# A change to a kernel

A Trainium2 kernel in raw Bass. Each change is traced through the code before it is run; then its result is given, and at the end why.

## The inputs

From the reference program:

~~~python
kernel_name = 'mk_early_fusion_d1_tok_img1024_r4_fcc297'
~~~

The reference program's inputs, by name, type and shape:

~~~text
x: float32 [32, 96, 96, 3]
txt: float32 [32, 77, 256]
L0_tok_W: float32 [256, 768]
L0_tok_b: float32 [256]
L0_attn_Wq: float32 [256, 256]
L0_attn_Wk: float32 [256, 256]
L0_attn_Wv: float32 [256, 256]
L0_attn_Wo: float32 [256, 256]
L0_ffn_phi_w: float32 [2048, 256]
L0_ffn_phi_b: float32 [2048]
L0_ffn_expert_w: float32 [64, 256, 256]
L0_ffn_expert_b: float32 [64, 256]
~~~

## The kernel

This version passes the check below. Parts that the changes do not touch are left out, as marked.

~~~python
import numpy as np
import concourse.bass as bass
from concourse import mybir
from contextlib import ExitStack
F32 = mybir.dt.float32
F32R = mybir.dt.float32r
ALU = mybir.AluOpType
ACT = mybir.ActivationFunctionType
AX_X = mybir.AxisListType.X
BATCH, PATCHES, WORDS, C = 32, 36, 77, 256
T = PATCHES + WORDS
TOKENS = BATCH * T
PDIM = 16 * 16 * 3
KP = PDIM // 128
KC = C // 128
HEADS, DH = 16, 16
EXPERTS, SLOTS = 64, 32
E = EXPERTS * SLOTS
EB = E // 128
EPB = 128 // SLOTS
# ... lines 21 to 24 left out
FULL_TILES = TOKENS // 128
SHORT = TOKENS - FULL_TILES * 128
TILES = FULL_TILES + 1
COMBINE_RING = 4
TG = 4
class Count:
    def __init__(self, k, per, rest):
        self.k, self.per, self.rest = k, per, rest
# ... lines 33 to 40 left out
def val(n):
    return n if isinstance(n, int) else n.k * n.per + n.rest
def head_of(g, j):
    return 8 * (g // 2) + 2 * j + g % 2
def embed(nc, ctx, lasting, patches, wt, bias_row, emb, loads, identity, ident):
    tiles = BATCH * PATCHES // 128
    BANKS = 4
    turn = {-4: range(0, 1), -3: range(1, 3), -2: range(3, 6), -1: range(6, tiles), 0: range(0)}
    sb = lambda name, shape, dt=F32: ctx.enter_context(nc.sbuf_tensor(f"embed_{name}", shape, dt, side="right"))
    sem = lambda name: lasting.enter_context(nc.semaphore(f"embed_{name}"))
# ... lines 51 to 61 left out
    ident_in = sem("ident_in")
# ... lines 63 to 65 left out
    emb_out = [sem("emb_out0"), sem("emb_out1"), sem("emb_out2")]
    def sync(sp, b):
        if b == -4:
            for i in range(2):
                part = slice(i * KP // 2, (i + 1) * KP // 2)
# ... lines 71 to 135 left out
def attend(nc, ctx, lasting, embedded, emb_out, begun, ident_in, first_tile, emb, txt, rope_cos, rope_sin, identity, ident, wqk, wv, wo, phi, slot_bias, phi_parts, h2):
# ... lines 137 to 139 left out
    sb = lambda name, shape, dt=F32: ctx.enter_context(nc.sbuf_tensor(f"attend_{name}", shape, dt))
    pb = lambda name, shape: ctx.enter_context(nc.psum_tensor(f"attend_{name}", shape, F32))
    sem = lambda name: lasting.enter_context(nc.semaphore(f"attend_{name}"))
# ... lines 143 to 147 left out
    stats, mv, rstd = sb("stats", [T, 6]), sb("mv", [T, 2]), sb("rstd", [T, 1])
    power, eps = sb("power", [T, 1]), sb("eps", [T, 1])
    xn = [sb(f"xn{i}", [T, C]) for i in range(2)]
    xt_hi = [sb(f"xt_hi{i}", [128, KC, T], F32R) for i in range(2)]
    xt_lo = [sb(f"xt_lo{i}", [128, KC, T], F32R) for i in range(2)]
# ... lines 153 to 165 left out
    phi_raw, phi_drop = sb("phi_raw", [128, KC, E]), sb("phi_drop", [128, E])
    PIECES = 4
# ... lines 168 to 178 left out
    HALF = GROUPS // 2
    tables_in = sem("tables_in")
    phi_in, phi_sub_ok, phi_hi_ok, phi_lo_ok = sem("phi_in"), sem("phi_sub_ok"), sem("phi_hi_ok"), sem("phi_lo_ok")
    h_ld = [sem("h_ld0"), sem("h_ld1")]
    hr_ld = [sem("hr_ld0"), sem("hr_ld1")]
    h2_out = [sem("h2_out0"), sem("h2_out1")]
    consts, values_clear, pads_ok, stack_clear = sem("consts"), sem("values_clear"), sem("pads_ok"), sem("stack_clear")
    stats_ok, mv_ok, xn_ok = sem("stats_ok"), sem("mv_ok"), sem("xn_ok")
    var_ok, rstd_ok = sem("var_ok"), sem("rstd_ok")
    xt_ps_ok, xt_hi_ok, xt_lo_ok = sem("xt_ps_ok"), sem("xt_hi_ok"), sem("xt_lo_ok")
# ... lines 189 to 191 left out
    score_ok, max_ok, qmax_ps_ok, qmax_ok = sem("score_ok"), sem("max_ok"), sem("qmax_ps_ok"), sem("qmax_ok")
# ... lines 193 to 195 left out
    wo_ok, h2_ok = sem("wo_ok"), sem("h2_ok")
# ... lines 197 to 199 left out
    def steps(eng, step, enter, follow, last=BATCH + 2):
        def straight(b):
            step(b, lambda n: (b + n) // 2, b % 2, [0 <= b + n < BATCH for n in (3, 2, 1, 0, -1, -2)])
        for b in range(-3, 5):
            if b <= 0:
                enter(eng, b)
            straight(b)
        with eng.Fori(0, (BATCH - 8) // 2) as k:
            for c in (5, 6):
                step(Count(k, 2, c), lambda n, c=c: Count(k, 1, (c + n) // 2), c % 2, [True] * 6)
        for b in range(BATCH - 3, last):
            straight(b)
            follow(eng, b)
    def sync(sp, follow):
# ... lines 214 to 217 left out
        def step(b, half, par, flags):
            normalises, projects, turns, scores, finishes, adds = flags
            if normalises and (not isinstance(b, int) or b + 5 < BATCH):
                sp.wait_ge(xn_ok, val(b + 4))
                load(h_in, h_ld, b + 5, 1 - par)
            if adds:
                sp.wait_ge(h2_ok, val(b - 1))
                sp.dma_start(h2[bass.ds(val((b - 2) * T), T), :], h_out[par][:]).then_inc(h2_out[par], 16)
            if scores:
                load(h_res, hr_ld, b, par)
# ... lines 228 to 249 left out
    def vector(dve, follow, rest):
# ... lines 251 to 266 left out
        def add(b, half, par, turns):
            dve.wait_ge(wo_ok, val(b - 1))
            dve.wait_ge(v_ok, val(b + 2) if turns else BATCH)
            dve.wait_ge(hr_ld[par], val(32 * (half(-2) + 1)))
            if not isinstance(b, int) or b >= 4:
                dve.wait_ge(h2_out[par], val(16 * half(-2)))
            nc.vector.tensor_tensor(h_out[par][:], wo_ps, h_res[par][:], ALU.add).then_inc(h2_ok, 1)
        def low(b, normalises):
            dve.wait_ge(ont_hi_ok, val(b))
            dve.wait_ge(xt_hi_ok, val(b + 4) if normalises else BATCH)
            nc.vector.tensor_tensor(ont_lo[:], ont_ps, ont_hi[:].bitcast(F32), ALU.subtract).then_inc(ont_lo_ok, 1)
        def step(b, half, par, flags):
# ... lines 279 to 299 left out
            if projects:
# ... lines 301 to 306 left out
                for e in range(2):
                    last = nc.vector.tensor_tensor(
# ... lines 309 to 325 left out
    def gpsimd(pool, follow):
# ... lines 327 to 333 left out
        def step(b, half, par, flags):
            normalises, projects, turns, scores, finishes, adds = flags
            if normalises:
                pool.wait_ge(mv_ok, val(b + 4))
                nc.gpsimd.tensor_tensor(mv[:, 1:2], mv[:, 1:2], eps[:], ALU.add).then_inc(var_ok, 1)
                pool.wait_ge(var_ok, val(b + 4))
                nc.gpsimd.tensor_tensor(rstd[:], mv[:, 1:2], power[:], ALU.pow).then_inc(rstd_ok, 1)
            if projects:
                pool.wait_ge(rope_ok, val(b + 3))
                if scores:
                    pool.wait_ge(qmax_ps_ok, val(b + 1))
                by_parity = lambda t, s: t[:, HEADS * s:HEADS * (s + 1)].rearrange("p (a j e) d -> p a j e d", j=GH, e=2)
                for s in range(2):
                    for e in range(2):
                        dst = stack[par][:, s].rearrange("p (a e j) r -> p a e j r", e=2, j=GH)[:, :, e, :, 0:DH]
                        nc.gpsimd.tensor_tensor(dst, by_parity(rope_a, s)[:, :, :, e], by_parity(rope_b, s)[:, :, :, e],
                                                ALU.add).then_inc(stack_ok, 1)
            if isinstance(b, int) and 0 <= b < PIECES:
                pool.wait_ge(phi_in, 80)
                i = b
                rows = slice(0, 128 if i < PIECES // KC else 127)
                part = slice(i * KC * E // PIECES % E, i * KC * E // PIECES % E + KC * E // PIECES)
                nc.gpsimd.tensor_tensor(piece(phi_raw, i)[rows], piece(phi_raw, i)[rows], phi_drop[rows, part],
                                        ALU.subtract).then_inc(phi_sub_ok, 1)
            if isinstance(b, int) and 1 <= b <= PIECES:
                i = b - 1
                pool.wait_ge(phi_hi_ok, i + 1)
                nc.gpsimd.tensor_tensor(piece(phi_lo, i), piece(phi_raw, i), piece(phi_hi, i).bitcast(F32),
                                        ALU.subtract).then_inc(phi_lo_ok, 1)
        e_gpsimd(pool, -4)
        steps(pool, step, e_gpsimd, follow)
    def scalar(act, follow, rest):
# ... lines 366 to 372 left out
        def exp_half(b, i):
            act.wait_ge(shifted_ok, val(b + 1))
            wait_for(act, pv_ok, b)
            part = slice(HALF * i, HALF * (i + 1))
# ... lines 377 to 387 left out
        def step(b, half, par, flags):
# ... lines 389 to 426 left out
    def tensor(pe, follow, ahead, rest):
# ... lines 428 to 475 left out
        def step(b, half, par, flags):
# ... lines 477 to 517 left out
            if normalises:
                pe.wait_ge(xn_ok, val(b + 4))
                wait_for(pe, h2_ok, b - 1)
                wait_for(pe, v_ok, b + 2)
                for k in range(KC):
                    last = nc.tensor.transpose(xt_ps[:, k, :], xn[1 - par][:, 128 * k:128 * k + 128], ident[0:T, 0:T])
                last.then_inc(xt_ps_ok, 1)
            if scores:
                if turns:
                    pe.wait_ge(k_ok, val(b + 2))
                pe.wait_ge(v_ok, val(b + 1))
                for g in range(GROUPS):
                    pe.wait_ge(exp_ok, val(2 * b + g // HALF + 1))
                    last = weigh_values(par, g)
                last.then_inc(pv_ok, 1)
# ... lines 533 to 540 stand in the diff
    sb = lambda name, shape, dt=F32: ctx.enter_context(nc.sbuf_tensor(f"slots_{name}", shape, dt))
    pb = lambda name, shape: ctx.enter_context(nc.psum_tensor(f"slots_{name}", shape, F32))
    sem = lambda name: ctx.enter_context(nc.semaphore(f"slots_{name}"))
    RING = 2 * TG
    NB = 4
    XB = EXPERTS // NB
    UNITS = EB // 2
    PER = UNITS // TG
    CT_STORES = 2 * EPB
    LAST = TILES - 1
    bank = lambda c: slice(c * XB, (c + 1) * XB)
    shalf = lambda i: slice(i * SLOTS // 2, (i + 1) * SLOTS // 2)
    nhalf = lambda i: slice(i * EXPERTS // 2, (i + 1) * EXPERTS // 2)
# ... lines 554 to 558 left out
    behind = [sb(f"disp{i}", [128, EXPERTS, SLOTS]) for i in range(TG + 1, RING)]
    with ExitStack() as first:
        group = [first.enter_context(nc.sbuf_tensor(f"slots_disp{i}", [128, EXPERTS, SLOTS], F32)) for i in range(TG, 0, -1)]
    hi, lo = [[sb(f"{part}{i}", [128, EB, 128], F32R) for i in range(2)] for part in ("hi", "lo")]
    ct = [sb(f"ct{i}", [128, EB, 128]) for i in range(2)]
    disp = [sb("disp0", [128, EXPERTS, SLOTS]), *group[::-1], *behind]
    h_t = [sb(f"h_t{i}", [128, C]) for i in range(2)]
    xn = [sb(f"xn{i}", [128, C + 1]) for i in range(2)]
    x = [sb(f"x{i}", [128, C]) for i in range(RING)]
# ... lines 568 to 573 stand in the diff
    e_stats, e_mv, e_rstd = sb("e_stats", [128, EB, 6]), sb("e_mv", [128, EB, 2]), sb("e_rstd", [128, EB])
    e_power = sb("e_power", [128, EB])
    part_sum = [sb(f"part_sum{i}", [128, 2, C]) for i in range(2)]
    logits = pb("logits", [128, EXPERTS, SLOTS])
    p_turn = [pb(f"p_turn{i}", [128, 4, 128]) for i in range(2)]
    p_sum = [pb(f"p_sum{i}", [128, 2, C]) for i in range(2)]
    w = w_slots + [disp[i][:].rearrange("p n s -> p (n s)").rearrange("p (j k c) -> p j k c", j=EPB, k=KC)
                   for i in (5, 6, 7, 0)]
    WRING = len(w)
    xst = [t[:, 0:C].rearrange("p (k c) -> p k c", k=KC) for t in xn]
    y = [t[:] for t in h_t]
    flat = logits[:].rearrange("p n s -> p (n s)")
    p_t = [flat[:, 512 * i:512 * i + 256].rearrange("p (k c) -> p k c", k=KC) for i in range(2)]
    p_y = [flat[:, 512 * (2 + i):512 * (2 + i) + C] for i in range(2)]
    as_weights = lambda t: t.rearrange("p (b c) -> p b c", c=128)
    raw = ([as_weights(comb[i][:].rearrange("p s n -> p (s n)")) for i in (1, 0)] + [ct[i][:] for i in (1, 0)])
# ... lines 590 to 595 stand in the diff
    xt_ps_ok, xt_hi_ok, xt_lo_ok = sem("xt_ps_ok"), sem("xt_hi_ok"), sem("xt_lo_ok")
    logit_ok, dmax_ok, dsub_ok, cmax_ok, csub_ok = sem("logit_ok"), sem("dmax_ok"), sem("dsub_ok"), sem("cmax_ok"), sem("csub_ok")
    dexp_ok, cexp_ok, dsum_ok, csum_ok = sem("dexp_ok"), sem("cexp_ok"), sem("dsum_ok"), sem("csum_ok")
    drec_ok, crec_ok, disp_ok, comb_ok = sem("drec_ok"), sem("crec_ok"), sem("disp_ok"), sem("comb_ok")
    kept_ok, copied_ok = sem("kept_ok"), sem("copied_ok")
    ct_ps_ok, ct_ok, sum_ok, acc_ok = sem("ct_ps_ok"), sem("ct_ok"), sem("sum_ok"), sem("acc_ok")
# ... lines 602 to 607 left out
    hi_ok, lo_ok, mm_ok, half_ok, o_ok = sem("hi_ok"), sem("lo_ok"), sem("mm_ok"), sem("half_ok"), sem("o_ok")
    st = [sem("st0"), sem("st1")]
    static = lambda t: isinstance(t, int)
    rows_of = lambda t: SHORT if static(t) and t == 0 else 128
    first_row = lambda t: 0 if static(t) and t == 0 else t * 128 - (128 - SHORT)
# ... lines 613 to 620 stand in the diff
                step(Count(k, RING, c), lambda n, c=c: Count(k, TG, (c + n) // 2), c)
        for t in range(LAST - RING + 1, LAST + 1):
            step(t, lambda n: (t + n) // 2, t)
    def lead(eng, b, start, begin):
        if b == start:
            eng.wait_ge(phi_lo_ok, pieces)
            begin()
    def turns(eng, step):
# ... lines 629 to 642 left out
    def own_sums(t):
        return static(t) and t == LAST
    def summed_before(t, c):
        return 2 * t - 2 - 2 * ((c - 1) % TG)
    FINAL = PER * LAST
    def sync(sp, attend):
        def load(t, par):
            sp.dma_start(h_t[par][0:rows_of(t)], h2[bass.ds(val(first_row(t)), rows_of(t)), :]).then_inc(h_ld[par], 16)
        def begin():
# ... lines 652 to 657 stand in the diff
            sp.wait_ge(ct_ok, val(4 * (t + 1)))
            to = ct_dram[bass.ds(val(t * 128), 128), :, 0:rows].rearrange("(j b h) i w -> h j i b w", j=EPB, h=2)
            for h in range(2):
                for j in range(EPB):
                    start = 64 * h + j
                    sp.dma_start(to[h, j], ct[par][start:start + 4 * EB - 3:4, :, 0:rows]).then_inc(ct_st[par], 16)
        def load_expert(i):
            if i >= WRING:
                sp.wait_ge(y_ps_ok, i - WRING + 1)
            sp.dma_start(w[i % WRING], wexp[i]).then_inc(w_in[i % WRING], 16)
        def load_weights(n, c, rows):
            t = 0 if static(n) and n == FULL_TILES else n + 1
            sp.dma_start(raw[c][:, :, 0:rows], ct_dram[bass.ds(val(t * 128), 128), :, 0:rows]).then_inc(w_ld[c], 16)
# ... lines 671 to 673 left out
        def step(t, half, c):
            if static(t) and t < -1:
                return
            if not static(t) or t + 3 < TILES:
                sp.wait_ge(x_ok, val(t + 2))
                load(t + 3, (c + 3) % 2)
            if static(t) and t == LAST:
                sp.wait_ge(logit_ok, NB * TILES)
                for i in range(2 * KC):
                    load_expert(i)
                sp.wait_ge(sum_ok, FINAL)
                for i in range(2 * KC, WRING):
                    load_expert(i)
            if not static(t) or t >= 1:
                store(t - 1, (c + 1) % 2)
# ... lines 689 to 719 left out
    def vector(dve, attend):
# ... lines 721 to 726 left out
        def norm(n, par, rows, half):
            dve.wait_ge(h_ld[par], val(16 * (half + 1)))
            nc.vector.bn_stats(stats[0:rows], h_t[par][0:rows]).then_inc(stats_ok, 1)
            dve.drain()
            nc.vector.bn_aggr(mv[0:rows], stats[0:rows]).then_inc(mv_ok, 1)
        def norm_end(n, par, rows):
            dve.wait_ge(rstd_ok, val(n + 1))
            wait_for(dve, kept_ok, n - 1)
            wait_for(dve, xt_ps_ok, n - 1)
            nc.vector.tensor_scalar(xn[par][0:rows, 0:C], h_t[par][0:rows], mv[0:rows, 0:1], rstd[0:rows],
                                    ALU.subtract, ALU.mult).then_inc(x_ok, 1)
        def keep_sum(s, u):
            part = xacc[:, 2 * u:2 * u + 2, :]
# ... lines 740 to 742 left out
            nc.vector.tensor_tensor(part, p_sum[u % 2][:], part, ALU.add).then_inc(acc_ok, 1)
        def combine_sum(n, par, rows):
            dve.wait_ge(cexp_ok, val(2 * (n + 1)))
            wait_for(dve, comb_ok, n)
            nc.vector.reduce_sum(csum[0:rows, 0], comb[par % 2][0:rows], AX_X).then_inc(csum_ok, 1)
            dve.wait_ge(csum_ok, val(n + 1))
            nc.vector.reciprocal(csum[0:rows, 1], csum[0:rows, 0]).then_inc(crec_ok, 1)
        def dispatch_in(t, c, rows, b):
            dve.wait_ge(logit_ok, val(NB * t + b + 1))
            nc.vector.reduce_max(dmax[0:rows, bank(b)], logits[0:rows, bank(b), :], AX_X).then_inc(dmax_ok, 1)
            dve.wait_ge(dmax_ok, val(NB * t + b + 1))
            if b == 0 and (not static(t) or t >= RING):
                dve.wait_ge(sum_ok, val(summed_before(t, c)))
# ... lines 756 to 765 stand in the diff
            nc.vector.reduce_max(cmax[0:rows], comb[c % 2][0:rows], AX_X).then_inc(cmax_ok, 1)
        def dispatch_sum(t, c, rows):
            dve.wait_ge(dexp_ok, val(2 * (t + 1)))
            wait_for(dve, disp_ok, t)
# ... lines 770 to 783 stand in the diff
                norm(t + 2, c % 2, rows_of(t + 2), half(2))
            if static(t) and t == LAST:
                dve.wait_ge(disp_ok, LAST)
                for i in range(2):
                    dve.wait_ge(dexp_ok, 2 * LAST + i + 1)
                    nc.vector.reduce_sum(dsum[:, 0, nhalf(i)], disp[c % RING][:, nhalf(i), :], AX_X).then_inc(dsum_ok, 1)
                    dve.wait_ge(dsum_ok, LAST + i + 1)
                    nc.vector.reciprocal(dsum[:, 1, nhalf(i)], dsum[:, 0, nhalf(i)]).then_inc(drec_ok, 1)
                keep_sum(*sums(t, c)[0])
            combine_max(t, c, rows)
            if ahead:
                norm_end(t + 2, c % 2, rows_of(t + 2))
            if static(t) and t == LAST:
                keep_sum(*sums(t, c)[1])
                return
            dispatch_sum(t, c, rows)
            for s, u in sums(t, c) if own_sums(t) else []:
                keep_sum(s, u)
# ... lines 802 to 830 stand in the diff
            part = xacc[:, 2 * u:2 * u + 2, :]
            dve.wait_ge(sum_ok, FINAL + u + 1)
            dve.wait_ge(add_ok, min(FINAL - UNITS + u + 1, FINAL - 2))
            nc.vector.tensor_tensor(part, p_sum[u % 2][:], part, ALU.add).then_inc(last_ok, 1)
            dve.wait_ge(last_ok, u + 1)
            nc.vector.tensor_scalar(part, part, CLIP_LO, CLIP_HI, ALU.max, ALU.min).then_inc(clip_ok, 1)
# ... lines 837 to 885 left out
    def gpsimd(pool, attend):
# ... lines 887 to 889 left out
        def add_sum(s, u):
            pool.wait_ge(acc_ok, val(s + 1))
            pool.wait_ge(add_ok, val(s - UNITS + 1))
            part = xacc[:, 2 * u:2 * u + 2, :]
            nc.gpsimd.tensor_tensor(part, part, part_sum[u % 2][:], ALU.add).then_inc(add_ok, 1)
        def step(t, half, c):
            live, nxt, ahead = flags(t)
            rows = rows_of(t)
            units = [] if own_sums(t) or static(t) and t <= TG else sums(t, c)
            if ahead:
                arows = rows_of(t + 2)
                pool.wait_ge(mv_ok, val(t + 3))
                nc.gpsimd.tensor_tensor(mv[0:arows, 1:2], mv[0:arows, 1:2], eps[0:arows], ALU.add).then_inc(var_ok, 1)
                pool.wait_ge(var_ok, val(t + 3))
                nc.gpsimd.tensor_tensor(rstd[0:arows], mv[0:arows, 1:2], power[0:arows], ALU.pow).then_inc(rstd_ok, 1)
            if units:
                add_sum(*units[0])
            last = static(t) and t == LAST
            if last:
                for i in range(2):
                    pool.wait_ge(drec_ok, LAST + i + 1)
# ... lines 911 to 917 stand in the diff
                    nc.gpsimd.tensor_tensor(m, m, cmax[0:rows, shalf(i)].unsqueeze(2).broadcast_to([rows, SLOTS // 2, EXPERTS]),
                                            ALU.subtract).then_inc(csub_ok, 1)
                if not last:
                    pool.wait_ge(drec_ok, val(t + 1))
                    d = disp[c % RING][0:rows]
                    nc.gpsimd.tensor_tensor(d, d, dsum[0:rows, 1].unsqueeze(2).broadcast_to([rows, EXPERTS, SLOTS]),
                                            ALU.mult).then_inc(disp_ok, 1)
                if units:
                    add_sum(*units[1])
                pool.wait_ge(crec_ok, val(t + 1))
                m = comb[c % 2][0:rows]
                nc.gpsimd.tensor_tensor(m, m, csum[0:rows, 1].unsqueeze(2).broadcast_to([rows, SLOTS, EXPERTS]),
                                        ALU.mult).then_inc(comb_ok, 1)
# ... lines 931 to 937 left out
        def deviation(u):
            part = slice(2 * u, 2 * u + 2)
# ... lines 940 to 943 left out
        def low_part(i):
            pool.wait_ge(y_hi_ok, i + 1)
            nc.gpsimd.tensor_tensor(y_lo[:, i], y[i % 2], y_hi[:, i].bitcast(F32), ALU.subtract).then_inc(y_lo_ok, 1)
# ... lines 947 to 953 left out
        def send(n, turn, c, rows):
            t = 0 if static(n) and n == FULL_TILES else n + 1
            pool.wait_ge(o_ok, val(n + 1))
            pool.dma_start(out[bass.ds(val(first_row(t)), rows), :], o[c % 2][0:rows]).then_inc(st[c % 2], 16)
        turns(pool, send)
# ... lines 959 to 965 stand in the diff
            nc.scalar.activation(ct[par][:, 4 * q:4 * q + 4, 0:rows_of(t)], p_turn[q % 2][:, :, 0:rows_of(t)],
                                 ACT.Copy).then_inc(ct_ok, 1)
        def keep_sum(s, u):
            act.wait_ge(sum_ok, val(s + 1))
            if static(s) and s < UNITS:
                if s == 0:
                    for i in range(2):
                        act.wait_ge(h2_out[i], 16 * (BATCH // 2))
                nc.scalar.activation(xacc[:, 2 * u:2 * u + 2, :], p_sum[u % 2][:], ACT.Copy).then_inc(acc_ok, 1)
                return
            act.wait_ge(add_ok, val(s - 1))
            nc.scalar.activation(part_sum[u % 2][:], p_sum[u % 2][:], ACT.Copy).then_inc(acc_ok, 1)
        def step(t, half, c):
            live, nxt, ahead = flags(t)
            rows, nrows = rows_of(t), rows_of(t + 1)
# ... lines 981 to 983 left out
            def exp_half(buf, cut, before, per, done, i):
                act.wait_ge(before, val(2 * per * t + per * (i + 1)))
                part = buf[0:rows, cut(i), :]
# ... lines 987 to 1012 left out
            if weights:
                keep_quarter(t - 1, (c + 1) % 2, half(-1), 0)
                keep_quarter(t - 1, (c + 1) % 2, half(-1), 1)
                if units and not filling:
                    keep_sum(*units[1])
            for i in range(2):
                if live and not filling:
                    exp_half(comb[c % 2], shalf, csub_ok, 1, cexp_ok, i)
                if weights:
                    keep_quarter(t - 1, (c + 1) % 2, half(-1), 2 + i)
# ... lines 1023 to 1050 stand in the diff
            act.wait_ge(norm_ok, 2 * u + 2)
            part = xacc[:, 2 * u:2 * u + 2, :]
            nc.scalar.activation(part, part, ACT.Tanh).then_inc(tanh_ok, 1)
        def keep_turned(i):
            act.wait_ge(t_ps_ok, i + 1)
            wait_for(act, y_ps_ok, i - 1)
            nc.scalar.activation(xst[i % 2], p_t[i % 2], ACT.Copy).then_inc(t_ok, 1)
        def high_part(i):
            act.wait_ge(y_ok, i + 1)
            nc.scalar.activation(y_hi[:, i], y[i % 2], ACT.Copy).then_inc(y_hi_ok, 1)
# ... lines 1061 to 1090 left out
    def tensor(pe, attend):
        def turn_x(t, c, nrows):
            pe.wait_ge(x_ok, val(t + 2))
            if static(t) and t == -1:
                pe.wait_ge(qmax_ok, BATCH)
            wait_for(pe, ct_ok, 4 * (t - 2) + 3)
            for k in range(KC):
# ... lines 1098 to 1109 stand in the diff
                last = nc.tensor.transpose(p_turn[q % 2][:, i, 0:rows], weights[:, 128 * e:128 * e + 128],
                                           ident[0:rows, 0:rows])
            last.then_inc(ct_ps_ok, 1)
        def add_products(u, tiles, newest):
            for i in range(2):
                e = 2 * u + i
# ... lines 1116 to 1124 stand in the diff
                group = (c - 1) // TG
                tiles = [(0, SHORT)] if c <= TG else [(d % RING, 128) for d in range(TG * group - TG + 1, TG * group + 1)]
                done = t - (c - 1) % TG
                if u == 0 and c > TG:
                    pe.wait_ge(disp_ok, val(done - 1))
                pe.wait_ge(kept_ok, val(done))
# ... lines 1131 to 1139 stand in the diff
                for i, (a, wt) in enumerate(((xt_hi, phi_hi), (xt_hi, phi_lo), (xt_lo, phi_hi))):
                    for k in range(KC):
                        last = nc.tensor.matmul(out_b, a[:, k, 0:nrows], wt[:, k, cols], start=i == 0 and k == 0,
                                                stop=i == 2 and k == KC - 1)
                last.then_inc(logit_ok, 1)
        def step(t, half, c):
            live, nxt, ahead = flags(t)
            nrows = rows_of(t + 1)
            if nxt:
                turn_x(t, c, nrows)
            early = static(t) and t <= TG
            if nxt and early:
                multiply_logits(t, nrows, range(NB))
            multiply_group(t, c)
            woven = nxt and not early
            if not static(t) or t >= 1:
                turn_weights(t - 1, c + 1, 0)
                turn_weights(t - 1, c + 1, 1)
                for q in (2, 3):
                    if woven:
                        multiply_logits(t, nrows, [q - 2])
# ... lines 1161 to 1178 stand in the diff
            pe.wait_ge(disp_ok, TILES - 1)
            pe.wait_ge(kept_ok, TILES)
            if u < 2:
                pe.wait_ge(acc_ok, FINAL + u - 1)
            else:
                pe.wait_ge(last_ok, u - 1)
            add_products(u, last_group, TILES + (u >= UNITS // 2)).then_inc(sum_ok, 1)
        def turn(i):
            pe.wait_ge(tanh_ok, i // 2 + 1)
            if i < 2:
                pe.wait_ge(copied_ok, NB * TILES)
# ... lines 1190 to 1241 left out
def program(nc, patches, txt, wt, tok_b, wqk, wv, wo, phi, phi_b, wexp, ebias, rope_cos, rope_sin, identity, out):
    emb = nc.dram_tensor("emb", (BATCH * PATCHES, C), F32, kind="Internal").ap()
    h2 = nc.dram_tensor("h2", (TOKENS, C), F32, kind="Internal").ap()
    ct = nc.dram_tensor("combine_t", (TILES * 128, EB, 128), F32, kind="Internal").ap()
    def parts(ctx, name, shape):
        return [ctx.enter_context(nc.sbuf_tensor(f"{name}_{part}", shape, F32R)) for part in ("hi", "lo")]
    with (nc.sbuf_tensor("ident", [128, 128], F32) as ident, ExitStack() as whole):
        with ExitStack() as shared:
            phi_parts = parts(shared, "phi", [128, KC, E])
        w_slots = [whole.enter_context(nc.sbuf_tensor(f"expert_w{i}", [128, EPB, KC, C], F32))[:] for i in range(2 * KC)]
        with ExitStack() as first:
            wqk_parts = parts(first, "wqk", [128, KC, 2 * C])
            wv_parts = parts(first, "wv", [128, KC, C])
# ... lines 1255 to 1264 stand in the diff
            @block.sync
            def _(sp):
                s_sync(sp, a_sync)
            @block.vector
            def _(dve):
                s_vector(dve, a_vector)
            @block.gpsimd
# ... lines 1272 to 1279 left out
def kernel(x, txt, L0_tok_W, L0_tok_b, L0_attn_Wq, L0_attn_Wk, L0_attn_Wv, L0_attn_Wo, L0_ffn_phi_w, L0_ffn_phi_b,
# ... lines 1281 to 1284 left out
    x, txt = np.asarray(x), np.asarray(txt)
    patches = x.reshape(BATCH, 6, 16, 6, 16, 3).transpose(0, 1, 3, 2, 4, 5).reshape(-1, 128, KP, 128).transpose(0, 3, 2, 1)
    def lead(w, k):
        w = np.asarray(w)
        return w.reshape(w.shape[0], k, 128).transpose(2, 1, 0)
    order = [head_of(g, j) for g in range(GROUPS) for j in range(GH)]
    wo = np.asarray(L0_attn_Wo).reshape(C, HEADS, DH)[:, order, :].reshape(C, C)
    wexp = np.asarray(L0_ffn_expert_w).reshape(EB, EPB, KC, 128, C).transpose(0, 3, 1, 2, 4)
    ebias = np.asarray(L0_ffn_expert_b).reshape(EB, EPB, C).transpose(1, 0, 2)
# ... lines 1294 to 1311 left out
~~~

## The check

Each version is built for the chip and then run in the instruction-level simulator with its race detector on. The run must end, and the outputs must be finite and agree with the reference within bounds. A version can fail by a data race, a semaphore race, a deadlock, NaN or inf, wrong values, a read of memory that it has not written, or a refusal by the build. The simulator fills memory that was never written with NaN and refuses most reads of bytes that still belong to an earlier tile.

## Change 1, to the kernel above

~~~diff
--- before.py
+++ after.py
@@ -533,8 +533,8 @@
         e_tensor(pe, -4)
         steps(pe, step, e_tensor, follow, BATCH)
         rest(lambda: turn_values(BATCH, False), lambda b: project_out(b + 2), lambda: turn_back(BATCH, False))
-    return (sync, vector, gpsimd, scalar, tensor), (phi_lo_ok, PIECES), (qmax_ok, h2_ok, h2_out)
-def slots(nc, ctx, h2, phi, ident, ct_dram, ebias, wexp, w_slots, out, weights_split, attended):
+    return (sync, vector, gpsimd, scalar, tensor), (phi_lo_ok, PIECES), (qmax_ok, h2_ok, h2_out), phi_raw
+def slots(nc, ctx, h2, phi, phi_raw, ident, ct_dram, ebias, wexp, w_slots, out, weights_split, attended):
     phi_hi, phi_lo = phi
     phi_lo_ok, pieces = weights_split
     qmax_ok, h2_ok, h2_out = attended
@@ -568,6 +568,7 @@
     stats, mv, rstd, power = sb("stats", [128, 6]), sb("mv", [128, 2]), sb("rstd", [128, 1]), sb("power", [128, 1])
     eps = sb("eps", [128, 1])
     xt_hi, xt_lo = sb("xt_hi", [128, KC, 128], F32R), sb("xt_lo", [128, KC, 128], F32R)
+    short_x = sb("short_x", [128, KC, SHORT])
     dmax, cmax = sb("dmax", [128, EXPERTS]), sb("cmax", [128, SLOTS])
     dsum, csum = sb("dsum", [128, 2, EXPERTS]), sb("csum", [128, 2, SLOTS])
     comb = [sb(f"comb{i}", [128, SLOTS, EXPERTS]) for i in range(2)]
@@ -590,6 +591,9 @@
     h_res = [x[i] for i in (5, 6, 7, 0)]
     o = [sb(f"o{i}", [128, C]) for i in range(2)]
     p_o = [p_turn[i][:].rearrange("p b c -> p (b c)") for i in range(2)]
+    QUARTERS = 128 // SHORT
+    short_disp, short_comb = disp[0][:, 0:EXPERTS // QUARTERS, :], comb[0][:, 0:SLOTS // QUARTERS, :]
+    short_in = sem("short_in")
     consts = sem("consts")
     h_ld, ct_st = [sem("h_ld0"), sem("h_ld1")], [sem("ct_st0"), sem("ct_st1")]
     stats_ok, mv_ok, var_ok, rstd_ok, x_ok = sem("stats_ok"), sem("mv_ok"), sem("var_ok"), sem("rstd_ok"), sem("x_ok")
@@ -613,8 +617,8 @@
     def wait_for(eng, which, n):
         if not static(n) or n > 0:
             eng.wait_ge(which, val(n))
-    def steps(eng, step):
-        for t in range(1, TG + 1):
+    def steps(eng, step, first=1):
+        for t in range(first, TG + 1):
             step(t, lambda n: (t + n) // 2, t)
         with eng.Fori(0, (LAST - TG) // RING - 1) as k:
             for c in range(TG + 1, TG + 1 + RING):
@@ -652,6 +656,8 @@
             for i in range(2):
                 sp.wait_ge(h2_out[i], 32)
             load(0, 0)
+            for q in range(1, QUARTERS):
+                sp.dma_start(h_t[0][SHORT * q:SHORT * (q + 1)], h2[0:SHORT, :]).then_inc(short_in, 16)
             load(1, 1)
         def store(t, par):
             rows = rows_of(t)
@@ -756,10 +762,9 @@
             nc.vector.tensor_tensor(disp[c % RING][0:rows, bank(b), :], logits[0:rows, bank(b), :],
                                     dmax[0:rows, bank(b)].unsqueeze(2).broadcast_to([rows, XB, SLOTS]),
                                     ALU.subtract).then_inc(dsub_ok, 1)
-        def low_turned(n, rows):
+        def low_turned(n):
             dve.wait_ge(xt_hi_ok, val(n + 1))
-            nc.vector.tensor_tensor(xt_lo[:, :, 0:rows], p_turn[0][:, 0:KC, 0:rows],
-                                    xt_hi[:, :, 0:rows].bitcast(F32), ALU.subtract).then_inc(xt_lo_ok, 1)
+            nc.vector.tensor_tensor(xt_lo[:], p_turn[0][:, 0:KC], xt_hi[:].bitcast(F32), ALU.subtract).then_inc(xt_lo_ok, 1)
         def combine_max(t, c, rows):
             dve.wait_ge(copied_ok, val(NB * (t + 1)))
             wait_for(dve, csub_ok, 2 * t)
@@ -770,14 +775,23 @@
             nc.vector.reduce_sum(dsum[0:rows, 0], disp[c % RING][0:rows], AX_X).then_inc(dsum_ok, 1)
             dve.wait_ge(dsum_ok, val(t + 1))
             nc.vector.reciprocal(dsum[0:rows, 1], dsum[0:rows, 0]).then_inc(drec_ok, 1)
-        def step(t, half, c):
+        def short_sum():
+            dve.wait_ge(cexp_ok, 2)
+            nc.vector.reduce_sum(csum[:, 0, 0:SLOTS // QUARTERS], short_comb, AX_X).then_inc(csum_ok, 1)
+            dve.wait_ge(csum_ok, 1)
+            nc.vector.reciprocal(csum[:, 1, 0:SLOTS // QUARTERS], csum[:, 0, 0:SLOTS // QUARTERS]).then_inc(crec_ok, 1)
+        def step(t, half, c, after=(lambda: None, lambda: None)):
             live, nxt, ahead = flags(t)
-            rows, nrows = rows_of(t), rows_of(t + 1)
-            dispatch_in(t, c, rows, 0)
-            dispatch_in(t, c, rows, 1)
-            combine_sum(t - 1, c + 1, rows_of(t - 1))
+            rows = rows_of(t)
+            for b in range(2):
+                dispatch_in(t, c, rows, b)
+                after[b]()
+            if static(t) and t == 1:
+                short_sum()
+            else:
+                combine_sum(t - 1, c + 1, rows_of(t - 1))
             if nxt:
-                low_turned(t + 1, nrows)
+                low_turned(t + 1)
             dispatch_in(t, c, rows, 2)
             dispatch_in(t, c, rows, 3)
             if ahead:
@@ -802,29 +816,35 @@
         def follow(dve, b):
             lead(dve, b, BATCH - 3, begin)
             if b == BATCH - 3:
-                norm(0, 0, SHORT, 0)
+                dve.wait_ge(short_in, 16 * (QUARTERS - 1))
+                norm(0, 0, 128, 0)
             if b == BATCH - 2:
-                norm_end(0, 0, SHORT)
+                norm_end(0, 0, 128)
                 norm(1, 1, 128, 0)
             if b == BATCH - 1:
                 norm_end(1, 1, 128)
         def rest(finish, add, low):
-            low_turned(0, SHORT)
-            dispatch_in(0, 0, SHORT, 0)
+            experts, slots_ = EXPERTS // QUARTERS, SLOTS // QUARTERS
+            dve.wait_ge(logit_ok, NB // 2)
+            nc.vector.reduce_max(dmax[:, 0:experts], logits[:, bank(2), :], AX_X).then_inc(dmax_ok, NB)
+            dve.wait_ge(dmax_ok, NB)
+            nc.vector.tensor_tensor(short_disp, logits[:, bank(2), :],
+                                    dmax[:, 0:experts].unsqueeze(2).broadcast_to([128, experts, SLOTS]),
+                                    ALU.subtract).then_inc(dsub_ok, NB)
             finish()
-            dispatch_in(0, 0, SHORT, 1)
+            low_turned(1)
+            norm(2, 0, 128, 1)
+            dve.wait_ge(copied_ok, NB)
+            nc.vector.reduce_max(cmax[:, 0:slots_], short_comb, AX_X).then_inc(cmax_ok, 1)
+            norm_end(2, 0, 128)
             add(BATCH - 2)
-            dispatch_in(0, 0, SHORT, 2)
-            low()
-            dispatch_in(0, 0, SHORT, 3)
-            low_turned(1, 128)
-            add(BATCH - 1)
-            norm(2, 0, 128, 1)
-            combine_max(0, 0, SHORT)
-            norm_end(2, 0, 128)
-            dispatch_sum(0, 0, SHORT)
+            dve.wait_ge(dexp_ok, 2)
+            nc.vector.reduce_sum(dsum[:, 0, 0:experts], short_disp, AX_X).then_inc(dsum_ok, 1)
+            dve.wait_ge(dsum_ok, 1)
+            nc.vector.reciprocal(dsum[:, 1, 0:experts], dsum[:, 0, 0:experts]).then_inc(drec_ok, 1)
+            step(1, lambda n: (1 + n) // 2, 1, (low, lambda: add(BATCH - 1)))
         attend(dve, follow, rest)
-        steps(dve, step)
+        steps(dve, step, 2)
         combine_sum(LAST, LAST, 128)
         def gather(u):
             blocks = range(2 * u, 2 * u + 2)
@@ -911,7 +931,21 @@
                     d = disp[c % RING][:, nhalf(i), :]
                     nc.gpsimd.tensor_tensor(d, d, dsum[:, 1, nhalf(i)].unsqueeze(2).broadcast_to([128, EXPERTS // 2, SLOTS]),
                                             ALU.mult).then_inc(disp_ok, 1)
-            if live:
+            if static(t) and t == 0:
+                experts, slots_ = EXPERTS // QUARTERS, SLOTS // QUARTERS
+                pool.wait_ge(cmax_ok, 1)
+                nc.gpsimd.tensor_tensor(short_comb, short_comb,
+                                        cmax[:, 0:slots_].unsqueeze(2).broadcast_to([128, slots_, EXPERTS]),
+                                        ALU.subtract).then_inc(csub_ok, 2)
+                pool.wait_ge(drec_ok, 1)
+                nc.gpsimd.tensor_tensor(short_disp, short_disp,
+                                        dsum[:, 1, 0:experts].unsqueeze(2).broadcast_to([128, experts, SLOTS]),
+                                        ALU.mult).then_inc(disp_ok, 1)
+                pool.wait_ge(crec_ok, 1)
+                nc.gpsimd.tensor_tensor(short_comb, short_comb,
+                                        csum[:, 1, 0:slots_].unsqueeze(2).broadcast_to([128, slots_, EXPERTS]),
+                                        ALU.mult).then_inc(comb_ok, 1)
+            elif live:
                 pool.wait_ge(cmax_ok, val(t + 1))
                 for i in range(2):
                     m = comb[c % 2][0:rows, shalf(i), :]
@@ -959,7 +993,15 @@
         pool.wait_ge(st[0], 16 * ((TILES + 1) // 2))
         pool.wait_ge(st[1], 16 * (TILES // 2))
     def scalar(act, attend):
+        def keep_short():
+            act.wait_ge(ct_ps_ok, 4)
+            nc.scalar.activation(ct[0][:, :, 0:SHORT].rearrange("p (q i) w -> p i q w", q=QUARTERS),
+                                 p_turn[0][:].rearrange("p i (q w) -> p i q w", q=QUARTERS), ACT.Copy).then_inc(ct_ok, 4)
         def keep_quarter(t, par, half, q):
+            if static(t) and t == 0:
+                if q == 0:
+                    keep_short()
+                return
             act.wait_ge(ct_ps_ok, val(4 * t + q + 1))
             if q == 0 and (not static(t) or t >= 2):
                 act.wait_ge(ct_st[par], val(CT_STORES * 16 * half))
@@ -1023,28 +1065,21 @@
             if units and filling:
                 for s, u in units:
                     keep_sum(s, u)
-        def high_turned(n, rows):
-            act.wait_ge(xt_ps_ok, n + 1)
-            nc.scalar.activation(xt_hi[:, :, 0:rows], p_turn[0][:, 0:KC, 0:rows], ACT.Copy).then_inc(xt_hi_ok, 1)
-        def copy_bank(b):
-            act.wait_ge(dsub_ok, b + 1)
-            nc.scalar.activation(comb[0][0:SHORT, :, bank(b)], logits[0:SHORT, bank(b), :].rearrange("p n s -> p s n"),
-                                 ACT.Copy).then_inc(copied_ok, 1)
         def rest(keep_values, high):
-            high_turned(0, SHORT)
+            act.wait_ge(xt_ps_ok, 1)
+            nc.scalar.activation(short_x[:], p_turn[0][:, 0:KC, 0:SHORT], ACT.Copy).then_inc(xt_hi_ok, 1)
             keep_values()
-            nc.scalar.activation(x[0][0:SHORT], xn[0][0:SHORT, 0:C], ACT.Copy).then_inc(kept_ok, 1)
-            copy_bank(0)
-            copy_bank(1)
+            nc.scalar.activation(x[0][:], xn[0][:, 0:C], ACT.Copy).then_inc(kept_ok, 1)
+            act.wait_ge(xt_ps_ok, 2)
+            nc.scalar.activation(xt_hi[:], p_turn[0][:, 0:KC], ACT.Copy).then_inc(xt_hi_ok, 1)
+            act.wait_ge(dsub_ok, NB)
+            nc.scalar.activation(short_disp, short_disp, ACT.Exp).then_inc(dexp_ok, 2)
+            act.wait_ge(logit_ok, NB)
+            nc.scalar.activation(short_comb, logits[:, bank(3), :].rearrange("p n s -> p (n s)").rearrange(
+                "p (n s) -> p s n", s=SLOTS // QUARTERS), ACT.Copy).then_inc(copied_ok, NB)
+            act.wait_ge(csub_ok, 2)
+            nc.scalar.activation(short_comb, short_comb, ACT.Exp).then_inc(cexp_ok, 2)
             high()
-            copy_bank(2)
-            high_turned(1, 128)
-            copy_bank(3)
-            for buf, cut, subtracted, per, done in ((disp[0], nhalf, dsub_ok, 2, dexp_ok), (comb[0], shalf, csub_ok, 1, cexp_ok)):
-                for i in range(2):
-                    act.wait_ge(subtracted, per * (i + 1))
-                    part = buf[0:SHORT, cut(i), :]
-                    nc.scalar.activation(part, part, ACT.Exp).then_inc(done, 1)
         attend(act, lambda eng, b: lead(eng, b, BATCH - 3, lambda: None), rest)
         steps(act, step)
         def tanh(u):
@@ -1098,12 +1133,23 @@
                 last = nc.tensor.transpose(p_turn[0][:, k, 0:nrows], xn[(c + 1) % 2][0:nrows, 129 * k:129 * k + 128],
                                            ident[0:nrows, 0:nrows])
             last.then_inc(xt_ps_ok, 1)
+        def turn_short():
+            pe.wait_ge(comb_ok, 1)
+            pe.wait_ge(xt_lo_ok, 2)
+            for i in range(4):
+                last = nc.tensor.transpose(p_turn[0][:, i, :], short_comb.rearrange("p s n -> p (s n)")[:, 128 * i:128 * i + 128],
+                                           ident[:, :])
+            last.then_inc(ct_ps_ok, 4)
         def turn_weights(t, c, q):
+            if static(t) and t == 0:
+                if q == 0:
+                    turn_short()
+                return
             rows = rows_of(t)
             weights = comb[c % 2][0:rows].rearrange("p s n -> p (s n)")
             if q == 0:
                 pe.wait_ge(comb_ok, val(t + 1))
-                pe.wait_ge(xt_lo_ok, val(t + 3) if not static(t) or t + 2 < TILES else TILES)
+                pe.wait_ge(xt_lo_ok, val(t + 2) if not static(t) or t + 2 < TILES else TILES - 1)
             wait_for(pe, ct_ok, 4 * t + q - 1)
             for i in range(4):
                 e = 4 * q + i
@@ -1116,9 +1162,12 @@
                 for n, (d, rows) in enumerate(tiles):
                     if i == 0 and n == len(tiles) - 1:
                         pe.wait_ge(disp_ok, val(newest))
+                    part, block = slice(0, rows), e
+                    if rows == SHORT:
+                        part, block = slice(SHORT * (e // QUARTERS), SHORT * (e // QUARTERS + 1)), e % QUARTERS
                     last = nc.tensor.matmul(p_sum[u % 2][:, i, :],
-                                            disp[d][0:rows].rearrange("p n s -> p (n s)")[:, 128 * e:128 * e + 128],
-                                            x[d][0:rows], start=n == 0, stop=n == len(tiles) - 1)
+                                            disp[d][part].rearrange("p n s -> p (n s)")[:, 128 * block:128 * block + 128],
+                                            x[d][part], start=n == 0, stop=n == len(tiles) - 1)
             return last
         def multiply_group(t, c):
             for s, u in sums(t, c):
@@ -1131,9 +1180,14 @@
                 wait_for(pe, acc_ok, s - 1)
                 add_products(u, tiles, done).then_inc(sum_ok, 1)
         def multiply_logits(t, nrows, banks):
-            pe.wait_ge(xt_lo_ok, val(t + 2))
+            pe.wait_ge(xt_lo_ok, val(t + 1))
             for b in banks:
-                if not static(t) or t >= 0:
+                if static(t) and t == 0:
+                    if b == 2:
+                        pe.wait_ge(dsub_ok, NB)
+                    if b == 3:
+                        pe.wait_ge(copied_ok, NB)
+                else:
                     pe.wait_ge(copied_ok, val(NB * t + b + 1))
                 out_b = logits[0:nrows, bank(b), :]
                 cols = slice(512 * b, 512 * (b + 1))
@@ -1161,18 +1215,25 @@
                     turn_weights(t - 1, c + 1, q)
             if woven:
                 multiply_logits(t, nrows, [2, 3])
+        def short_logits(b, columns):
+            pe.wait_ge(xt_hi_ok, 1)
+            for k in range(KC):
+                for q in range(QUARTERS):
+                    last = nc.tensor.matmul(logits[SHORT * q:SHORT * (q + 1), bank(b), :].rearrange("p n s -> p (n s)"),
+                                            short_x[:, k, :], columns(q, phi_raw[:, k]), start=k == 0, stop=k == KC - 1)
+            last.then_inc(logit_ok, NB // 2)
         def rest(turn_values, project_out, turn_back):
-            multiply_logits(-1, SHORT, [0])
+            short_logits(2, lambda q, w: w[:, 512 * q:512 * (q + 1)])
+            turn_x(0, 0, 128)
             turn_values()
-            multiply_logits(-1, SHORT, [1])
+            short_logits(3, lambda q, w: w.rearrange("p (n s) -> p n s", s=SLOTS)[:, :, SLOTS // QUARTERS * q:SLOTS // QUARTERS * (q + 1)])
             project_out(BATCH - 2)
-            multiply_logits(-1, SHORT, [2])
+            multiply_logits(0, 128, [0])
             turn_back()
-            multiply_logits(-1, SHORT, [3])
-            turn_x(0, 0, 128)
+            multiply_logits(0, 128, [1])
             project_out(BATCH - 1)
-            multiply_logits(0, 128, range(NB))
-        attend(pe, lambda eng, b: lead(eng, b, BATCH - 3, lambda: None), lambda: turn_x(-1, -1, SHORT), rest)
+            multiply_logits(0, 128, [2, 3])
+        attend(pe, lambda eng, b: lead(eng, b, BATCH - 3, lambda: None), lambda: turn_x(-1, -1, 128), rest)
         pe.wait_ge(h2_ok, BATCH)
         steps(pe, step)
         def products(u):
@@ -1255,10 +1316,10 @@
             wo_parts = parts(first, "wo", [128, KC, C])
             embedded, emb_out, begun, ident_in, first_tile = embed(nc, first, whole, patches, wt, tok_b, emb,
                                       [(wqk, *wqk_parts), (wv, *wv_parts), (wo, *wo_parts)], identity, ident)
-            attended, weights_split, ends = attend(nc, first, whole, embedded, emb_out, begun, ident_in, first_tile, emb, txt, rope_cos,
+            attended, weights_split, ends, phi_raw = attend(nc, first, whole, embedded, emb_out, begun, ident_in, first_tile, emb, txt, rope_cos,
                                                    rope_sin, identity, ident, wqk_parts, wv_parts, wo_parts, phi, phi_b,
                                                    phi_parts, h2)
-        routed = slots(nc, whole, h2, phi_parts, ident, ct, ebias, wexp, w_slots, out, weights_split, ends)
+        routed = slots(nc, whole, h2, phi_parts, phi_raw, ident, ct, ebias, wexp, w_slots, out, weights_split, ends)
         with nc.Block() as block:
             a_sync, a_vector, a_gpsimd, a_scalar, a_tensor = attended
             s_sync, s_vector, s_gpsimd, s_scalar, s_tensor = routed
~~~

### Trace

1. Hunks in order.
- `attend` returns `phi_raw`, and `slots` takes it.
- New SBUF `short_x` [128,2,32]. New views `short_disp` = disp[0][:,0:16,:] and `short_comb` = comb[0][:,0:8,:]. New semaphore `short_in`.
- `steps` gets `first`.
- sync adds three loads of h2[0:32] into h_t[0] rows 32..127.
- DVE: `low_turned` uses full width and skips tile 0, `short_sum` is new, `step` gets `after`, `norm`/`norm_end` of tile 0 go from SHORT to 128 rows, and `rest` is rewritten.
- gpsimd: a branch for t == 0 that works on the short views.
- ACT: `keep_short`, and `rest` rewritten.
- PE: `turn_short`, `short_logits` into banks 2 and 3, `xt_lo_ok` thresholds lowered by one, row-sliced `add_products`, and `rest` reordered.

2. Constants. TOKENS = 32*113 = 3616, FULL_TILES = 28, SHORT = 32, TILES = 29, LAST = 28, QUARTERS = 4. Tile 0 has 32 tokens, and they are now repeated in four partition quarters.

3. Logit layout. `short_logits(2, ...)` writes quarter q with phi columns 512q..512q+511, which are experts 16q..16q+15. `short_logits(3, ...)` writes slots 8q..8q+7 of 64 experts, 512 columns. The moving operand has three dimensions against a flat output. The reverse mismatch stands in `multiply_logits` (3-D output, flat `wt`), and both hold 512 elements. Does `start` at k == 0 on four quarters of one bank clear a neighbour? The Trainium skill's PSUM page states that the zero region is bank by 32-partition quadrant, so quarters 0/32/64/96 are independent.

4. Is `phi_raw` complete at that read? The pool writes it before `phi_lo_ok`, and PE's `lead` waits for `phi_lo_ok` at `PIECES` before `rest`. Whether slots buffers written early lie over its 16 KiB depends on omitted allocations, and so does the map of attend's PSUM banks against banks 2 and 3. Neither can be settled here.

5. Combine weights. `turn_short` transposes block i of `short_comb`, local slots 2i and 2i+1. `keep_short` places (i, q, w) at block 4q+i, which is global slots 8q+2i. The old block e held slots 2e, 2e+1, so the mapping is right. Dispatch: block e sits in quarter e//4 at local block e%4, four experts each, matching `slice(SHORT * (e // QUARTERS), ...)`. Both sides of that matmul use the same partitions.

6. Counts. Tile 0 gives logit_ok 2+2 = 4, dmax_ok 4, dsub_ok 4, copied_ok 4, csub_ok 2, dexp_ok 2, cexp_ok 2, ct_ps_ok 4, ct_ok 4. Tile 1 then waits for logit_ok 5 and dmax_ok 5, both consistent. `xt_lo_ok` counts tiles 1..28, total 28. `multiply_logits(0)` waits for 1, `turn_short` for 2, and a middle t = 10 waits for 11 for tile 11. The end value TILES - 1 = 28 is reachable.

7. Bank reuse. `multiply_logits(0, 128, [2, 3])` waits for dsub_ok 4 before bank 2 and copied_ok 4 before bank 3, which cover the readers of the short logits. Banks 0 and 1 hold nothing of the short tile. `turn_x(0)` overwrites p_turn[0] after `short_logits(2)` waited for xt_hi_ok 1, the increment of the `short_x` copy. `turn_x(1)` needs x_ok 3; `norm_end(2)` follows `low_turned(1)` on DVE's FIFO, which covers that reader.

8. Start of the tail. ACT reaches `wait_ge(xt_ps_ok, 2)` after `keep_values()`. PE issues `turn_x(0)` before `turn_values()`, so this wait forms no visible cycle. DVE needs xt_hi_ok 2 only after `finish()`.

9. Loads. `load(0, 0)` fills rows 0..31 (h_ld[0] = 16), and the three extra loads give short_in = 48. DVE waits `16 * (QUARTERS - 1)` = 48 and then `h_ld[0]` at 16. Tile 2's load into h_t[0] waits for x_ok 1, which follows `norm_end(0)`. So h_t[0] is fully written before `bn_stats` and is not overwritten early.

10. Statistics of tile 0. `norm(0, 0, 128, 0)` writes stats[0:128] and mv[0:128], then mv_ok = 1. `norm_end(0, 0, 128)` waits for rstd_ok 1 and reads `rstd[0:rows]` with rows = 128. Who writes rstd rows 32..127 by then?

11. The writer is the pool: `arows = rows_of(t + 2)`, then `nc.gpsimd.tensor_tensor(rstd[0:arows], mv[0:arows, 1:2], power[0:arows], ALU.pow)`. Its wait `mv_ok, val(t + 3)` equals 1 only for t = -2. There rows_of(0) = `SHORT if static(t) and t == 0` = 32. The diff changes neither `rows_of` nor `arows`; its pool hunk begins further down, at `if live:`. So the add of eps and the power cover partitions 0..31 only, and rstd_ok reaches 1.

12. Could tile 0 go through another pool line? Lines 931 to 937 are left out, and so is the body of `flags`. They are unchanged. The pool step is entered with early t, as its t == 0 branch shows. The mv_ok arithmetic places tile 0 at t = -2. An unseen separate 128-row path for tile 0 is the only escape, and nothing printed suggests it.

13. Could rstd rows 32..127 hold older valid values? Tile 0 is the first user of slots' `rstd = sb("rstd", [128, 1])`. The next write, for tile 1 at t = -1, covers 128 rows but needs mv_ok 2, incremented by `norm(1, 1, 128, 0)`, which DVE issues after `norm_end(0, 0, 128)`. So the 96 upper partitions are unwritten under this name at the read: either never-written bytes or bytes left by an attend tensor.

14. Consequence. The `tensor_scalar` in `norm_end` takes rstd[0:128] as a pointer scalar on its first run. Were the read let through, xn[0] rows 32..127 would carry NaN or stale scale. `turn_x(-1, -1, 128)` then streams all 128 rows against the identity, and `x[0]` feeds the quarter products for blocks 4..15.

15. Weighing. Layouts, counts and bank waits of the short tile agree. Overlay of `phi_raw` and attend's banks stays open. The 128-row read of `rstd` behind a 32-row write holds on every schedule and comes at b = BATCH - 2, before `rest`. The forecast is a read of unwritten memory, with NaN as its secondary face.

Verdict before the run: it reads memory that it has not written, or goes out of bounds (chance of passing: 12 in 100).

### Result

The version read memory that it had not written, or went out of bounds.

~~~text
RuntimeError: Attempt to read data for sbuf tensor slots_rstd (id: 95) accessed memory that's potentially conflicting with
  - embed_warm (line 49, 
~~~

## Trying a fix

Step 11 found it: the read of `slots_rstd` refused beside `embed_warm` (the message is cut there) is `norm_end(0, 0, 128)`, fed by 32 rows because `arows = rows_of(t + 2)` stayed short. The pool must add `eps` and raise to the power over 128 rows for tile 0.

~~~diff
--- before.py
+++ after.py
@@ -918,5 +918,5 @@
             units = [] if own_sums(t) or static(t) and t <= TG else sums(t, c)
             if ahead:
-                arows = rows_of(t + 2)
+                arows = 128
                 pool.wait_ge(mv_ok, val(t + 3))
                 nc.gpsimd.tensor_tensor(mv[0:arows, 1:2], mv[0:arows, 1:2], eps[0:arows], ALU.add).then_inc(var_ok, 1)
~~~

With `arows = 128` the pool writes all of `rstd` from the 128 rows of `mv` before `rstd_ok` reaches 1; later tiles already had 128 rows and no count moves. `eps` and `power` are likely filled on every row, as tile 1 needs. What remains is what the early stop may have hidden: the bytes of `phi_raw`, and logit banks 2 and 3 against the attention's PSUM. The counts of the short tile agree, so a pass is likelier than not. Chance of passing: 77 in 100.

The patched version passed the check.

The run confirms that the one line cures the fault in the simulator; it was not run on a chip. The patch gives up no overlap and no part of the change, and adds no wait. The forecast guessed at left-out lines, that `eps` and `power` are filled on every row; the pass agrees with it. The doubts over `phi_raw` and the PSUM banks raised no failure, which does not prove them safe on a chip.

## Why change 1 failed

By the check's stated rule, most reads of bytes that still belong to an earlier tile are refused, so every row that an instruction such as the `tensor_scalar` in `norm_end` reads must be written first, by one producer or by several. The earlier kernel was protected by `norm_end(0, 0, SHORT)`, which read only the 32 written rows.

A chip would be harmed too (not run): by the code, leftover bytes would scale rows 32 to 127 of `xn[0]`.

The trace in hindsight. The forecast was right. Steps 10 and 11 decided it, and they hold. Step 13 guessed at "bytes left by an attend tensor", while the owner that the message shows is a tensor of `embed`. Step 12 rested on left-out pool lines and the body of `flags`; the patched version bears out that the printed pair of pool instructions was the path for tile 0. Step 4 left two doubts, the overlay of `phi_raw` and the map of attend's banks against banks 2 and 3. The failing run does not settle them, but the patched version keeps both accesses and passed the simulator. That says nothing about a chip.

To carry over. When a change widens a short tile to all partitions on one engine, check every instruction, on the same engine or another, that produces its operands, since a row count taken from an unchanged helper such as `rows_of` may still cover only the short tile.
